# A change to a kernel

A Trainium2 kernel in raw Bass. Each change is traced through the code before it is run; then its result is given, and at the end why.

## The inputs

From the reference program:

~~~python
kernel_name = 'mk_gnn_ffn_d1_gnn_r8_933d51'
~~~

The reference program's inputs, by name, type and shape:

~~~text
x: float32 [1250, 512]
src: int32 [20000]
dst: int32 [20000]
L0_gnn_W_self: float32 [512, 512]
L0_gnn_W_neigh: float32 [512, 512]
L0_gnn_b: float32 [512]
L0_ffn_w_gate: float32 [1408, 512]
L0_ffn_w_up: float32 [1408, 512]
L0_ffn_w_down: float32 [512, 1408]
~~~

## The kernel

This version passes the check below. Parts that the changes do not touch are left out, as marked.

~~~python
from contextlib import ExitStack
import concourse.bass as bass
from concourse import mybir
F32 = mybir.dt.float32
F32R = mybir.dt.float32r
BF16 = mybir.dt.bfloat16
U16 = mybir.dt.uint16
I32 = mybir.dt.int32
ALU = mybir.AluOpType
ACT = mybir.ActivationFunctionType
P = 128
WIN = 40
# ... lines 13 to 15 left out
Q_EPS = 1e-5
SLOPE = 0.01
def gnn_ffn(nc, x, src, dst, w_self, w_neigh, bias, w_gate, w_up, w_down, out):
    N, D = x.shape
    E = src.shape[0]
    F = w_gate.shape[0]
    TP = 125
    NT = N // TP
    KD = D // P
    NF = F // P
    NC = -(-E // P)
    NCP = 160
    EPD = E // N
    STEP = P // EPD
    LEAD = (WIN - STEP) // 2
    NB = -(-N // WIN)
    assert (N, D, E, F) == (TP * NT, 512, EPD * N, 1408) and NC == 157 and WIN % STEP == 0
# ... lines 33 to 40 stand in the diff
    base = 17408
# ... lines 42 to 49 stand in the diff
    assert base <= 229368, base
    used = {"small": 0}
    def place(name, shape, dt, region, offset=0):
        return nc.alloc_sbuf_tensor_at(name, shape, dt, offset=at[region] + offset)
    def small(name, shape, dt):
        width = {F32: 4, F32R: 4, I32: 4, BF16: 2, U16: 2}[dt]
        for n in shape[1:]:
# ... lines 57 to 63 stand in the diff
    tq_d = place("tq_d", [P, KD, F], BF16, "tq_d")
# ... lines 65 to 75 stand in the diff
    assert RW == D and MAGS * RW * 4 <= HOT * NT * WIN * 2 + 96
    y_hi = place("y_hi", [TP, NT, D], F32R, "y")
    y_lo = place("y_lo", [TP, NT, D], F32R, "y", NT * D * 4)
# ... lines 79 to 85 stand in the diff
    h_lo = place("h_lo", [P, h_slots, CW], F32R, "y", h_slots * CW * 4)
    g_acc = place("g_acc", [P, 2, CW], F32, "y", 8 * CW * 4)
    u_acc = place("u_acc", [P, 2, CW], F32, "y", 10 * CW * 4)
    sg = place("sg", [P, 2, CW], F32, "y", 12 * CW * 4)
    hh = place("hh", [P, 2, CW], F32, "y", 14 * CW * 4)
    t_gu = place("t_gu", [P, 2, 2, D], F32R, "a")
    t_d = place("t_d", [P, 2, D], F32R, "a", 16 * D)
# ... lines 93 to 99 stand in the diff
    ones_r = small("ones_r", [P, 2], F32R)
    eps = small("eps", [P, 1], F32)
    iota = small("iota", [P, 512], U16)
    win0 = small("win0", [P, NCP], F32)
    dst_f = small("dst_f", [P, NCP], F32)
    src_hi = small("src_hi", [P, NCP], F32)
    src_lo = small("src_lo", [P, NCP], F32)
    key = small("key", [P, NCP], F32)
# ... lines 108 to 114 stand in the diff
    thr = small("thr", [P, 132], F32)
    bn = small("bn", [P, NT, 6], F32)
    mv = small("mv", [P, NT, 2], F32)
    sd = small("sd", [P, NT], F32)
    rs = small("rs", [P, NT], F32)
    rdeg = small("rdeg", [P, NT], F32)
# ... lines 121 to 123 left out
    mv1 = small("mv1", [P, NT, 2], F32)
    sd1 = small("sd1", [P, NT], F32)
    rs1 = small("rs1", [P, NT], F32)
# ... lines 127 to 133 stand in the diff
        bank = [ctx.enter_context(nc.psum_tensor(f"bank{i}", [P, 512], F32)) for i in range(8)]
        def bf(i):
            return bank[i][:, :].bitcast(BF16)
        def sem(name):
            return ctx.enter_context(nc.semaphore(name))
        const_done = sem("const_done")
# ... lines 140 to 142 left out
        w_neigh_in = sem("w_neigh_in")
        w_self_in = sem("w_self_in")
        bias_in = sem("bias_in")
        raw_in = [sem(f"raw_in{i}") for i in range(RAWS)]
        out_done = sem("out_done")
        prep = sem("prep")
# ... lines 149 to 156 left out
        y_ready = sem("y_ready")
        z_ready = sem("z_ready")
        yhi_done = sem("yhi_done")
        ylo_done = sem("ylo_done")
        z_out = sem("z_out")
        z_done = sem("z_done")
        src_wide = sem("src_wide")
        hot_made = sem("hot_made")
        hot_used = sem("hot_used")
        block_done = sem("block_done")
# ... lines 167 to 172 stand in the diff
        def chunks_in(slot):
            def upto(s):
# ... lines 175 to 184 left out
        loads = []
# ... lines 186 to 195 left out
        job_load = [(l, i) for l, (_, n) in enumerate(loads) for i in range(n)]
        JOBS = len(job_load)
        load_end = [sum(n for _, n in loads[:l + 1]) for l in range(len(loads))]
# ... lines 199 to 204 left out
        def raw_of(j):
            l, i = job_load[j]
            return raw[:, l % RAWS, i * P:(i + 1) * P]
# ... lines 208 to 214 stand in the diff
                return max(0, min(JOBS1, -(-JOBS1 * (s - lag + 1) // (SLOTS - 16))))
            return range(upto(slot - 1), upto(slot))
        GB, GC = 50, 32
        GK, GQ = N // GB, NCP // GC
        gen_hot = sem("gen_hot")
        gen_used = sem("gen_used")
        gen_out = sem("gen_out")
        gen_sum = sem("gen_sum")
        gen_taken = sem("gen_taken")
        deg_rows = sem("deg_rows")
        deg_row_out = sem("deg_row_out")
        deg_ready = sem("deg_ready")
        rdeg_done = sem("rdeg_done")
        n_ready = sem("n_ready")
        hsum = sem("hsum")
        leaky = sem("leaky")
        squares = sem("squares")
# ... lines 232 to 235 left out
        root1 = sem("root1")
        rstd1 = sem("rstd1")
# ... lines 238 to 250 stand in the diff
        assert NU == 3 * NF and CT[2][1] * TQ <= CW + CT[2][0] * TQ
        unit = {fc: u for u, fc in enumerate(UNITS)}
# ... lines 253 to 269 left out
        for n in range(NU + LAG):
# ... lines 271 to 275 left out
            for u in FINAL:
                if n == (u + LAG + 1 if u < NU - 3 else NU + LAG - 1):
                    for t in range(*CT[UNITS[u][1]]):
# ... lines 279 to 285 stand in the diff
                added[p] = len(added) + 1
        out_of = {t: v for v in FINAL for t in range(*CT[UNITS[v][1]])}
# ... lines 288 to 323 left out
        def nodes_of(u):
            a, b = CT[UNITS[u][1]]
            return slice(a * TQ, b * TQ)
# ... lines 327 to 417 stand in the diff
            def load_x(g):
                a, b = LN_GROUPS[g]
                rows = x[a * TP:b * TP, :].rearrange("(t p) d -> p t d", p=TP)
# ... lines 421 to 427 stand in the diff
                n = E // P - P
                sp.dma_start(e_i[0:n, 2 * i + 1, :], v[P * P:(P + n) * P].rearrange("(c e) -> c e", e=P)).then_inc(edges_in, 16)
# ... lines 430 to 436 stand in the diff
            for l, (w, n) in enumerate(loads):
                if l >= RAWS:
                    sp.wait_ge(ternary, load_end[l - RAWS])
                sp.dma_start(raw[:, l % RAWS, 0:n * P], w).then_inc(raw_in[l % RAWS], 16)
            for t, what in pieces:
                if what == "O":
                    if by_act(t, what):
                        sp.wait_ge(d_added, added[t, what])
# ... lines 445 to 450 left out
        def _(pool):
# ... lines 452 to 455 left out
            for m in (ident, ident_b):
                nc.gpsimd.affine_select(out=m[:], in_=m[:], compare_op=ALU.is_equal, fill=0.0, base=0,
                                        pattern=[[-1, P]], channel_multiplier=1).then_inc(const_done, 1)
            nc.gpsimd.iota(win0[:], pattern=[[STEP, NCP]], base=-LEAD, channel_multiplier=0,
                           allow_small_or_imprecise_dtypes=True).then_inc(const_done, 1)
            nc.gpsimd.iota(iota[:], pattern=[[1, 512]], base=0, channel_multiplier=0,
                           allow_small_or_imprecise_dtypes=True).then_inc(const_done, 1)
            nc.gpsimd.iota(blk0[:], pattern=[[GB, GK]], base=0, channel_multiplier=0,
# ... lines 464 to 489 stand in the diff
                    w = width(u)
                    pool.wait_ge(silu_done, u + 1)
# ... lines 492 to 494 left out
                    nc.gpsimd.tensor_tensor(hh[:, u % 2, 0:w], sg[:, u % 2, 0:w], u_acc[:, u % 2, 0:w], ALU.mult).then_inc(h_done, 1)
# ... lines 496 to 509 left out
        def _(act):
# ... lines 511 to 520 left out
            def batches_in(slot):
                cs = chunks_in(slot + 3)
                return [c // SB for c in cs if c % SB == 0]
            def abs_of(j):
                l, i = job_load[j]
                act.wait_ge(raw_in[l % RAWS], 16 * (l // RAWS + 1))
                if i == 0 and l >= MAGS:
                    act.wait_ge(ternary, load_end[l - MAGS])
# ... lines 529 to 535 stand in the diff
                    act.wait_ge(prep, 6)
                for b in batches_in(slot):
                    spread_src(b)
                if slot == 0:
# ... lines 540 to 542 left out
                    nc.scalar.activation(xnT[:, 0, 0:KD * TP], bank[3][:, 0:KD * TP], ACT.Copy).then_inc(xnT_done, 1)
# ... lines 544 to 546 left out
                if slot == 11:
                    layernorm_root(LN_GROUPS[3], stats, mv, sd, root)
# ... lines 549 to 557 stand in the diff
                if slot < SLOTS:
                    for j in jobs_in(slot, 6):
                        abs_of(j)
                    for k in blocks_ending(slot):
                        act.wait_ge(block_done, k + 1)
                        n = min(WIN, N - k * WIN)
                        nc.scalar.activation(
# ... lines 565 to 573 stand in the diff
            def normalize1(t):
                act.wait_ge(rstd1, 2 * t + 2)
                if t >= 2:
                    act.wait_ge(x1n_T, t - 1)
                nc.scalar.activation(xn[0:TP, t % 2, :], x_sb[:, t, :], ACT.Identity, bias=shift[0:TP, t:t + 1],
# ... lines 579 to 585 stand in the diff
            def ternary_out(f, down):
                act.wait_ge(t_ready, turn_T["T", f, down] + 1)
                if f >= 2:
                    act.wait_ge(piece_ready, index[last_of[f - 2], "D0" if down else "U3"] + 1)
                if not down:
                    nc.scalar.activation(t_gu[:, f % 2, :, :].rearrange("p a d -> p (a d)"), bf(7)[:, 0:2 * D],
                                         ACT.Sign).then_inc(t_done, 1)
# ... lines 593 to 598 stand in the diff
                act.wait_ge(leaky, n + 1)
                if n >= 1:
                    act.wait_ge(squares, n)
                nc.scalar.activation(bank[3][0:TP, :], z[:, n, :], ACT.Square, accum_out=ss[0:TP, n:n + 1]).then_inc(squares, 1)
                act.wait_ge(squares, n + 1)
# ... lines 604 to 609 left out
                else:
                    if n >= 3:
# ... lines 612 to 619 stand in the diff
                nc.scalar.activation(to, bank_of(u, what)[:, 0:width(u)], ACT.Copy, scale=nscale[:, j:j + 1]).then_inc(act_took, 1)
# ... lines 621 to 674 left out
        def _(dve):
            steps = [0]
            def link(ins):
                steps[0] += 1
                ins.then_inc(prep, 1)
                dve.wait_ge(prep, steps[0])
# ... lines 681 to 692 left out
            def reciprocals(i):
                a, b = LN_GROUPS[i]
                dve.wait_ge(root, i + 1)
# ... lines 696 to 705 stand in the diff
            reciprocals(0)
            normalize(0)
            dve.wait_ge(edges_in, 96)
            nc.vector.tensor_copy(e_f[:], e_i[:]).then_inc(prep, 1)
# ... lines 710 to 723 left out
            link(nc.vector.scalar_tensor_tensor(out=tmp[:], in0=key[:], scalar=1.0, in1=win0[:], op0=ALU.add, op1=ALU.mult))
            link(nc.vector.tensor_scalar(key[:], tmp[:], 1.0, None, ALU.subtract))
# ... lines 726 to 734 stand in the diff
                    statistics(LN_GROUPS[2])
# ... lines 736 to 749 left out
                if slot < SLOTS:
                    for c in chunks_in(slot + 1):
# ... lines 752 to 756 left out
                        if c >= HOT:
                            dve.wait_ge(hot_used, c - HOT + 1)
                        nc.vector.tensor_scalar(hot_dst[:, c % HOT, :], iota[:, 0:NT * WIN], key[:, c:c + 1], None,
# ... lines 760 to 777 stand in the diff
                nc.vector.scalar_tensor_tensor(out=z[:, t, :], in0=z[:, t, :], scalar=SLOPE, in1=z[:, t, :],
                                               op0=ALU.mult, op1=ALU.max).then_inc(leaky, 1)
            def residual(t, between=None):
# ... lines 781 to 783 left out
                nc.vector.reciprocal(inv[0:TP, t:t + 1], nrm[0:TP, t:t + 1]).then_inc(inv_done, 1)
# ... lines 785 to 793 left out
            def shift1(t):
                dve.wait_ge(root1, t + 1)
                nc.vector.reciprocal(rs1[0:TP, t:t + 1], sd1[0:TP, t:t + 1]).then_inc(rstd1, 1)
                dve.wait_ge(rstd1, 2 * t + 1)
                nc.vector.scalar_tensor_tensor(out=shift[0:TP, t:t + 1], in0=mv1[0:TP, t, 0:1], scalar=-1.0, in1=rs1[0:TP, t:t + 1],
                                               op0=ALU.mult, op1=ALU.mult).then_inc(rstd1, 1)
            def x1_low(t):
                dve.wait_ge(xhi_done, t + 1)
                nc.vector.tensor_tensor(x1_lo[:, t, 0:KD * TQ], x1_bank(t)[:, 0:KD * TQ],
                                        x1_hi[:, t, :, :].rearrange("p k s -> p (k s)").bitcast(F32),
# ... lines 804 to 819 stand in the diff
                w, k, j = width(u), int(what[1]), job_of(u, what)
                to = {"G": g_acc[:, u % 2, 0:w], "U": u_acc[:, u % 2, 0:w], "D": acc[:, k, nodes_of(u)]}[what[0]]
                dve.wait_ge(piece_ready, index[u, what] + 1)
# ... lines 823 to 840 left out
            for n in range(NU + LAG):
# ... lines 842 to 862 left out
                for t, what in pieces:
                    if what == "O" and n == turn_of[t, what] and not by_act(t, what):
                        dve.wait_ge(piece_ready, index[t, what] + 1)
                        nc.vector.tensor_tensor(x_sb[:, t, :], bank_of(t, what)[0:TP, :], x_sb[:, t, :],
                                                ALU.add).then_inc(dve_took, 1)
        @block.tensor
        def _(pe):
            def transpose_xn(t, ready, to, done, n=TP):
                pe.wait_ge(ready, t + 1)
# ... lines 872 to 877 stand in the diff
                for k, d0, w0, n in parts:
                    if c == first_chunk[k] and k >= 3:
                        pe.wait_ge(block_out, k - 2)
                    last = nc.tensor.matmul(
# ... lines 882 to 884 left out
                        start=c == first_chunk[k], stop=c == last_chunk[k], skip_group_check=True)
                    if c == last_chunk[k]:
# ... lines 887 to 893 stand in the diff
                if i == 0:
                    pe.wait_ge(xnT_done, t + 1)
# ... lines 896 to 906 stand in the diff
                    pe.wait_ge(prep, 2)
                    for e, (rows, col) in enumerate(((P, 0), (32, P), (P, NCP), (32, NCP + P))):
                        last = nc.tensor.transpose(bank[5][:, col:col + rows], e_f[0:rows, e, :], ident[0:rows, 0:rows])
                    last.then_inc(edges_T, 1)
                if slot == 5:
# ... lines 912 to 928 stand in the diff
                            last = nc.tensor.transpose(bf(7)[:, a * D + k * P:a * D + (k + 1) * P],
                                                       tq_gu[:, a * NF + f, k * P:(k + 1) * P], ident_b[:])
                else:
# ... lines 932 to 966 stand in the diff
                if through7[i - 1][0] == "T":
                    pe.wait_ge(t_done, turn_T[through7[i - 1]] + 1)
                else:
                    pe.wait_ge(xlo_done, through7[i - 1][1] + 1)
# ... lines 971 to 974 left out
            for i, (u, what) in enumerate(pieces):
                if i >= len(RING):
# ... lines 977 to 984 stand in the diff
                    for o in range(1, KD):
                        if by_act(v, f"D{o}"):
                            pe.wait_ge(d_added, added[v, f"D{o}"])
                    for k in range(KD):
                        last = nc.tensor.transpose(bank_of(u, what)[0:TP, k * P:(k + 1) * P], acc[:, k, u * TQ:u * TQ + TP], ident[:])
                    last.then_inc(piece_ready, 1)
# ... lines 991 to 1032 left out
~~~

## The check

Each version is built for the chip and then run in the instruction-level simulator with its race detector on. The run must end, and the outputs must be finite and agree with the reference within bounds. A version can fail by a data race, a semaphore race, a deadlock, NaN or inf, wrong values, a read of memory that it has not written, or a refusal by the build. The simulator fills memory that was never written with NaN and refuses most reads of bytes that still belong to an earlier tile.

## Change 1, to the kernel above

~~~diff
--- before.py
+++ after.py
@@ -33,8 +33,9 @@
     HOT = 5
     RW = 4 * P
     RAWS = 4
-    ROW = [(0, 418), (418, 416), (834, 416)]
-    ROW_BANK = [2, 3, 1]
+    DEG = [(0, 3), (3, 6), (6, NT)]
+    DEG_SLOT = [36, 57]
+    DEG_COL = 500
     TQ = 126
     CT = [(0, 3), (3, 6), (6, NT)]
     CW = 512
@@ -42,8 +43,8 @@
     at = {}
     for name, size in (
         ("x", NT * D * 4), ("tq_gu", 2 * NF * D * 2), ("tq_d", KD * F * 2), ("xz", NT * D * 4), ("raw", RAWS * RW * 4),
-        ("w", KD * 2 * D * 4), ("hot", HOT * NT * WIN * 2 + 96), ("y", 2 * NT * D * 4), ("a", NT * N * 4),
-        ("xn", 2 * D * 4), ("small", 12288),
+        ("w_n", KD * D * 4), ("hot", HOT * NT * WIN * 2 + 96), ("w_s", KD * D * 4), ("y", 2 * NT * D * 4), ("a", NT * N * 4),
+        ("xn", 2 * D * 4), ("small", 13184),
     ):
         at[name] = base
         base += -(-size // 32) * 32
@@ -57,7 +58,7 @@
             width *= n
         o = used["small"]
         used["small"] = o + -(-width // 32) * 32
-        assert used["small"] <= 12288, 0
+        assert used["small"] <= 13184, 0
         return place(name, shape, dt, "small", o)
     x_sb = place("x_sb", [TP, NT, D], F32, "x")
     tq_gu = place("tq_gu", [P, 2 * NF, D], BF16, "tq_gu")
@@ -65,11 +66,11 @@
     xnT = place("xnT", [P, NT, D], F32, "xz")
     z = place("z", [TP, NT, D], F32, "xz")
     raw = place("raw", [P, RAWS, RW], F32, "raw")
-    w_sb = place("w_sb", [P, KD, 2 * D], F32, "w")
+    w_n = place("w_n", [P, KD, D], F32, "w_n")
+    w_s = place("w_s", [P, KD, D], F32, "w_s")
     hot_dst = place("hot_dst", [P, HOT, NT * WIN], BF16, "hot")
     SB, SBS = 8, 3
     hot_src = place("hot_src", [P, SBS, SB, P], BF16, "tq_d")
-    deg_row = place("deg_row", [2, N], F32, "w")
     MAGS = 2
     mag_early = place("mag_early", [P, MAGS, RW], F32, "y", (2 * NT - MAGS) * D * 4)
     mag_late = place("mag_late", [P, MAGS, RW], F32, "hot")
@@ -79,7 +80,7 @@
     a_t = place("a_t", [TP, NT, N], F32R, "a")
     e_i = place("e_i", [P, 4, P], I32, "a")
     e_f = place("e_f", [P, 4, P], F32, "a", 4 * P * 4)
-    x1_hi = place("x1_hi", [P, NT, KD, TQ], F32R, "w")
+    x1_hi = place("x1_hi", [P, NT, KD, TQ], F32R, "w_n")
     x1_lo = place("x1_lo", [P, NT, KD * P], F32R, "xz")
     h_slots = 4
     h_hi = place("h_hi", [P, h_slots, CW], F32R, "y")
@@ -93,7 +94,8 @@
     acc = place("acc", [P, KD, NT * TQ], F32, "a", 24 * D)
     d_one = place("d_one", [P, 3, 2, CW], F32, "a", 32512)
     assert 24 * D + KD * NT * TQ * 4 <= 32512 and 32512 + 6 * CW * 4 <= NT * N * 4
-    assert 16 * CW * 4 <= at["a"] - at["y"] and NT * KD * TQ * 4 <= at["y"] - at["w"]
+    assert 16 * CW * 4 <= at["a"] - at["y"] and NT * KD * TQ * 4 <= at["y"] - at["w_n"]
+    assert 4 * KD * TQ * 4 <= at["hot"] - at["w_n"] and 6 * KD * TQ * 4 <= at["w_s"] - at["w_n"]
     ident = small("ident", [P, P], F32)
     ident_b = small("ident_b", [P, P], BF16)
     ones = small("ones", [P, P], F32)
@@ -108,7 +110,6 @@
     tmp = small("tmp", [P, NCP], F32)
     inside = small("inside", [P, 1], F32)
     flag = small("flag", [P, 1], I32)
-    good = small("good", [P, 1], F32)
     bias_b = small("bias_b", [P, D], F32)
     absum = small("absum", [P, 132], F32)
     nscale = small("nscale", [P, 132], F32)
@@ -127,7 +128,7 @@
     shift = small("shift", [P, NT], F32)
     hot_gen = place("hot_gen", [P, NT * 50], BF16, "hot")
     src_gen = place("src_gen", [P, P], BF16, "hot", 1024)
-    deg_sum = small("deg_sum", [P, NT], F32)
+    deg_row = small("deg_row", [2, DEG_COL], F32)
     blk0 = small("blk0", [P, 25], F32)
     xn = place("xn", [TQ, 2, D], F32, "xn")
     with ExitStack() as ctx:
@@ -167,6 +168,7 @@
         block_out = sem("block_out")
         abs_done = sem("abs_done")
         scales = sem("scales")
+        nscales = sem("nscales")
         ternary = sem("ternary")
         SLOTS = 8 * NT
         FIRST = 6
@@ -208,7 +210,10 @@
         def mag_of(j):
             l, i = job_load[j]
             return (mag_early if l < LOADS1 else mag_late)[:, l % MAGS, i * P:(i + 1) * P]
-        LOADS1 = 2 * NF + 3
+        Z1 = list(range(0, NT, 2))
+        Z2 = list(range(1, NT, 2))
+        z_place = {t: i for i, t in enumerate(Z1 + Z2)}
+        LOADS1 = 15
         JOBS1 = load_end[LOADS1 - 1]
         def jobs_in(slot, lag):
             def upto(s):
@@ -238,13 +243,12 @@
         normed1 = sem("normed1")
         x1n_T = sem("x1n_T")
         def x1_bank(t):
-            return bank[4 + t % 2 if t < 7 else 7]
+            return bank[t % 2 if t < 7 else 7]
         xhi_done = sem("xhi_done")
         xlo_done = sem("xlo_done")
-        NL = len(loads) - LOADS1
-        def down_jobs(n):
-            lo, hi = (LOADS1 + max(0, min(NL, 3 * i // 2)) for i in (n, n + 1))
-            return range(load_end[lo - 1], load_end[hi - 1])
+        def late_jobs(i):
+            l = LOADS1 + i
+            return range(load_end[l - 1], load_end[l]) if LOADS1 <= l < len(loads) else range(0)
         UNITS = [(0, 0), (0, 1), (1, 0), (1, 1), (0, 2), (1, 2)]
         UNITS += [(f, c) for f in range(2, NF - 2) for c in range(3)] + [(f, c) for c in (2, 0, 1) for f in (NF - 2, NF - 1)]
         NU = len(UNITS)
@@ -279,7 +283,7 @@
                         pieces.append((t, "O"))
                         turn_of[t, "O"] = n
         index = {p: i for i, p in enumerate(pieces)}
-        RING = [2, 6, 0, 1, 5, 3, 4]
+        RING = [2, 6, 1, 0, 4, 3, 5]
         added = {}
         for p in pieces:
             if by_act(*p) and (p[1] == "O" or p[1][0] == "D" and UNITS[p[0]][0]):
@@ -327,91 +331,80 @@
         def job_of(u, what):
             f, k = UNITS[u][0], int(what[1])
             return {"G": KD * f + k, "U": KD * (NF + f) + k, "D": 2 * KD * NF + down_order.index((k, f))}[what[0]]
-        def general_dve(dve):
-            any_outside = dve.value_load(flag[0:1, 0:1])
+        def general_dve(dve, any_outside):
             with dve.If(any_outside):
                 dve.wait_ge(block_out, NB)
                 dve.wait_ge(hot_used, NC - 1)
                 dve.sem_inc(gen_out, 1)
-                dve.sem_inc(gen_taken, 1)
-                for sweep in range(2):
+                with dve.Fori(0, GK) as k:
                     with dve.Fori(0, GQ) as q:
-                        with dve.Fori(0, GK) as k:
-                            cs = bass.ds(q * GC, GC)
-                            dve.drain()
-                            dve.wait_ge(gen_sum, 1 + (sweep * GQ + q) * NT)
-                            nc.vector.tensor_scalar(tmp[:, 0:GC], dst_f[:, cs], blk0[:, bass.ds(k, 1)], None, ALU.subtract)
-                            dve.drain()
-                            nc.vector.tensor_scalar(win0[:, 0:GC], tmp[:, 0:GC], 0.0, None, ALU.is_ge)
-                            dve.drain()
-                            nc.vector.scalar_tensor_tensor(out=win0[:, 0:GC], in0=tmp[:, 0:GC], scalar=float(GB - 1),
-                                                           in1=win0[:, 0:GC], op0=ALU.is_le, op1=ALU.mult)
-                            nc.vector.scalar_tensor_tensor(out=key[:, 0:GC], in0=src_hi[:, cs], scalar=float(GB),
-                                                           in1=tmp[:, 0:GC], op0=ALU.mult, op1=ALU.add)
-                            dve.drain()
-                            nc.vector.scalar_tensor_tensor(out=tmp[:, 0:GC], in0=key[:, 0:GC], scalar=1.0, in1=win0[:, 0:GC],
-                                                           op0=ALU.add, op1=ALU.mult)
-                            dve.drain()
-                            nc.vector.tensor_scalar(key[:, 0:GC], tmp[:, 0:GC], 1.0, None, ALU.subtract)
-                            dve.drain()
-                            nc.vector.tensor_copy(tmp[:, 0:GC], src_lo[:, cs])
-                            dve.drain()
-                            done = ((sweep * GQ + q) * GK + k) * GC
-                            for j in range(GC):
-                                dve.wait_ge(gen_used, 1 + done + j)
-                                nc.vector.tensor_scalar(src_gen[:, 0:TP], iota[:, 0:TP], tmp[:, j:j + 1], None, ALU.is_equal)
-                                nc.vector.tensor_scalar(hot_gen[:, 0:NT * GB], iota[:, 0:NT * GB], key[:, j:j + 1], None,
-                                                        ALU.is_equal).then_inc(gen_hot, 1)
-                            dve.wait_ge(gen_used, 1 + done + GC)
-                            for s in range(NT):
-                                last = nc.vector.tensor_scalar(a_t[:, s, bass.ds(k * GB, GB)], bank[7][0:TP, s * GB:(s + 1) * GB],
-                                                               1.0, None, ALU.mult)
-                            last.then_inc(gen_out, 1)
-                        for t in range(NT):
-                            dve.wait_ge(gen_sum, 1 + (sweep * GQ + q) * NT + t + 1)
-                            if sweep == 0:
-                                nc.vector.tensor_copy(tmp[0:TP, 0:1], bank[6][0:TP, 0:1])
-                                dve.drain()
-                                nc.vector.tensor_tensor(deg_sum[0:TP, t:t + 1], deg_sum[0:TP, t:t + 1], tmp[0:TP, 0:1],
-                                                        ALU.add).then_inc(gen_taken, 1)
-                            else:
-                                nc.vector.scalar_tensor_tensor(out=z[:, t, :], in0=bank[6][0:TP, :], scalar=deg_sum[0:TP, t:t + 1],
-                                                               in1=z[:, t, :], op0=ALU.mult, op1=ALU.add).then_inc(gen_taken, 1)
-                    if sweep == 0:
+                        cs = bass.ds(q * GC, GC)
                         dve.drain()
-                        nc.vector.tensor_scalar(rdeg[0:TP, :], deg_sum[0:TP, :], 1.0, None, ALU.max)
+                        nc.vector.tensor_scalar(tmp[:, 0:GC], dst_f[:, cs], blk0[:, bass.ds(k, 1)], None, ALU.subtract)
                         dve.drain()
-                        nc.vector.reciprocal(deg_sum[0:TP, :], rdeg[0:TP, :])
+                        nc.vector.tensor_scalar(win0[:, 0:GC], tmp[:, 0:GC], 0.0, None, ALU.is_ge)
                         dve.drain()
-        def general_pe(pe):
-            any_outside = pe.value_load(flag[0:1, 0:1])
+                        nc.vector.scalar_tensor_tensor(out=win0[:, 0:GC], in0=tmp[:, 0:GC], scalar=float(GB - 1),
+                                                       in1=win0[:, 0:GC], op0=ALU.is_le, op1=ALU.mult)
+                        nc.vector.scalar_tensor_tensor(out=key[:, 0:GC], in0=src_hi[:, cs], scalar=float(GB),
+                                                       in1=tmp[:, 0:GC], op0=ALU.mult, op1=ALU.add)
+                        dve.drain()
+                        nc.vector.scalar_tensor_tensor(out=tmp[:, 0:GC], in0=key[:, 0:GC], scalar=1.0, in1=win0[:, 0:GC],
+                                                       op0=ALU.add, op1=ALU.mult)
+                        dve.drain()
+                        nc.vector.tensor_scalar(key[:, 0:GC], tmp[:, 0:GC], 1.0, None, ALU.subtract)
+                        dve.drain()
+                        nc.vector.tensor_copy(tmp[:, 0:GC], src_lo[:, cs])
+                        dve.drain()
+                        done = (k * GQ + q) * GC
+                        for j in range(GC):
+                            dve.wait_ge(gen_used, 1 + done + j)
+                            nc.vector.tensor_scalar(src_gen[:, 0:TP], iota[:, 0:TP], tmp[:, j:j + 1], None, ALU.is_equal)
+                            nc.vector.tensor_scalar(hot_gen[:, 0:NT * GB], iota[:, 0:NT * GB], key[:, j:j + 1], None,
+                                                    ALU.is_equal).then_inc(gen_hot, 1)
+                    dve.wait_ge(gen_used, 1 + (k + 1) * (GQ * GC))
+                    for s in range(NT):
+                        last = nc.vector.tensor_scalar(a_t[:, s, bass.ds(k * GB, GB)], bank[7][0:TP, s * GB:(s + 1) * GB],
+                                                       1.0, None, ALU.mult)
+                    last.then_inc(gen_out, 1)
+                for c, (a, b) in enumerate(DEG[:2]):
+                    dve.wait_ge(gen_sum, c + 1)
+                    nc.vector.tensor_copy(deg_row[:, 0:(b - a) * TP], bank[7][0:2, 0:(b - a) * TP]).then_inc(gen_taken, 1)
+                dve.wait_ge(gen_sum, 3)
+        def degree_row(c):
+            a, b = DEG[c]
+            n = (b - a) * TP + (b - a) % 2
+            for s in range(NT):
+                last = nc.tensor.matmul(bank[7][0:2, 0:n], ones_r[0:TP, :], a_t[:, s, a * TP:a * TP + n],
+                                        start=s == 0, stop=s == NT - 1)
+            return last
+        def degree_columns(c):
+            a, b = DEG[c]
+            for t in range(a, b):
+                last = nc.tensor.matmul(bank[7][0:TP, DEG_COL + t:DEG_COL + t + 1], deg_row[0:1, (t - a) * TP:(t - a + 1) * TP],
+                                        ones[0:1, 0:1], start=True, stop=True, skip_group_check=True)
+            return last
+        def general_pe(pe, any_outside):
             with pe.If(any_outside):
-                pe.wait_ge(z_done, NT)
-                pe.wait_ge(ylo_done, NT)
+                pe.wait_ge(deg_row_out, 2)
                 pe.sem_inc(gen_used, 1)
-                pe.sem_inc(gen_sum, 1)
-                for sweep in range(2):
-                    with pe.Fori(0, GQ) as q:
-                        with pe.Fori(0, GK) as k:
-                            done = ((sweep * GQ + q) * GK + k) * GC
-                            pe.wait_ge(gen_out, 1 + (sweep * GQ + q) * GK + k)
-                            for j in range(GC):
-                                pe.wait_ge(gen_hot, done + j + 1)
-                                nc.tensor.matmul(bank[7][0:TP, 0:NT * GB], src_gen[:, 0:TP], hot_gen[:, 0:NT * GB],
-                                                 start=j == 0, stop=j == GC - 1).then_inc(gen_used, 1)
-                        pe.wait_ge(gen_out, 1 + (sweep * GQ + q + 1) * GK)
-                        for t in range(NT):
-                            pe.wait_ge(gen_taken, 1 + (sweep * GQ + q) * NT + t)
-                            if sweep == 0:
-                                for s in range(NT):
-                                    last = nc.tensor.matmul(bank[6][0:TP, 0:2], a_t[:, s, t * TP:(t + 1) * TP], ones_r[0:TP, :],
-                                                            start=s == 0, stop=s == NT - 1)
-                            else:
-                                for s in range(NT):
-                                    for y in (y_hi, y_lo):
-                                        last = nc.tensor.matmul(bank[6][0:TP, :], a_t[:, s, t * TP:(t + 1) * TP], y[:, s, :],
-                                                                start=s == 0 and y is y_hi, stop=s == NT - 1 and y is y_lo)
-                            last.then_inc(gen_sum, 1)
+                with pe.Fori(0, GK) as k:
+                    pe.wait_ge(gen_out, 1 + k)
+                    for j in range(GC):
+                        pe.wait_ge(gen_hot, k * (GQ * GC) + j + 1)
+                        nc.tensor.matmul(bank[7][0:TP, 0:NT * GB], src_gen[:, 0:TP], hot_gen[:, 0:NT * GB],
+                                         start=j == 0, stop=False, skip_group_check=True).then_inc(gen_used, 1)
+                    with pe.Fori(1, GQ) as q:
+                        for j in range(GC):
+                            pe.wait_ge(gen_hot, (k * GQ + q) * GC + j + 1)
+                            nc.tensor.matmul(bank[7][0:TP, 0:NT * GB], src_gen[:, 0:TP], hot_gen[:, 0:NT * GB],
+                                             start=False, stop=False, skip_group_check=True).then_inc(gen_used, 1)
+                pe.wait_ge(gen_out, 1 + GK)
+                for c in range(2):
+                    degree_row(c).then_inc(gen_sum, 1)
+                    pe.wait_ge(gen_taken, c + 1)
+                    last = degree_columns(c)
+                last.then_inc(gen_sum, 1)
         block = ctx.enter_context(nc.Block())
         @block.sync
         def _(sp):
@@ -421,7 +414,7 @@
                 sp.dma_start(x_sb[0:112, a:b, :], rows[0:112]).then_inc(x_in[g], 16)
                 sp.dma_start(x_sb[112:TP, a:b, :], rows[112:TP]).then_inc(x_in[g], 16)
             load_x(0)
-            sp.dma_start(w_sb[:, :, 0:D], w_neigh.rearrange("(k p) n -> p k n", p=P)).then_inc(w_neigh_in, 16)
+            sp.dma_start(w_n[:], w_neigh.rearrange("(k p) n -> p k n", p=P)).then_inc(w_neigh_in, 16)
             sp.wait_ge(const_done, 1)
             for i, v in enumerate((src, dst)):
                 sp.dma_start(e_i[:, 2 * i, :], v[0:P * P].rearrange("(c e) -> c e", e=P)).then_inc(edges_in, 16)
@@ -430,7 +423,7 @@
                 sp.dma_start(e_i[n:n + 1, 2 * i + 1, 0:E - (P + n) * P],
                              v[(P + n) * P:E].rearrange("(c e) -> c e", c=1)).then_inc(edges_in, 16)
             load_x(1)
-            sp.dma_start(w_sb[:, :, D:2 * D], w_self.rearrange("(k p) n -> p k n", p=P)).then_inc(w_self_in, 16)
+            sp.dma_start(w_s[:], w_self.rearrange("(k p) n -> p k n", p=P)).then_inc(w_self_in, 16)
             load_x(2)
             load_x(3)
             sp.dma_start(bias_b[:, :], bias.rearrange("(a n) -> a n", a=1).to_broadcast([P, D])).then_inc(bias_in, 16)
@@ -464,26 +457,26 @@
                            allow_small_or_imprecise_dtypes=True).then_inc(const_done, 1)
             nc.gpsimd.memset(ones[:], 1.0).then_inc(const_done, 1)
             nc.gpsimd.memset(eps[:], LN_EPS).then_inc(const_done, 1)
-            nc.gpsimd.memset(deg_sum[:], 0.0).then_inc(const_done, 1)
             nc.gpsimd.memset(xn[:], 0.0).then_inc(const_done, 1)
             def scales_of(l):
                 js = slice(load_end[l] - loads[l][1], load_end[l])
                 pool.wait_ge(abs_done, load_end[l])
                 nc.gpsimd.tensor_scalar(thr[:, js], absum[:, js], 0.5 / P, 0.5 * Q_EPS, ALU.mult, ALU.add).then_inc(scales, 1)
-                nc.gpsimd.tensor_scalar(nscale[:, js], absum[:, js], 1.0 / P, Q_EPS, ALU.mult, ALU.add).then_inc(scales, 1)
-            for slot in range(SLOTS + 8):
-                t, i = divmod(slot, 8)
-                for j in jobs_in(slot, 7):
-                    l, g = job_load[j]
-                    if g == loads[l][1] - 1:
-                        scales_of(l)
-                if i == 4 and 1 <= t <= NT:
-                    if t == 1:
-                        pool.wait_ge(bias_in, 16)
-                    pool.wait_ge(z_out, t)
-                    nc.gpsimd.tensor_tensor(z[:, t - 1, :], z[:, t - 1, :], bias_b[0:TP, :], ALU.add).then_inc(z_done, 1)
-            for l in range(LOADS1, len(loads)):
+            def add_bias(t):
+                pool.wait_ge(z_out, z_place[t] + 1)
+                nc.gpsimd.tensor_tensor(z[:, t, :], z[:, t, :], bias_b[0:TP, :], ALU.add).then_inc(z_done, 1)
+            for l in range(LOADS1):
                 scales_of(l)
+            pool.wait_ge(bias_in, 16)
+            add_bias(0)
+            for n in range(NT):
+                for l in range(LOADS1 + 3 * n, min(LOADS1 + 3 * n + 3, len(loads))):
+                    if l == LOADS1 + 3 * n + 2:
+                        add_bias(n + 1)
+                    scales_of(l)
+                if LOADS1 + 3 * n + 2 >= len(loads) and n + 1 < NT:
+                    add_bias(n + 1)
+            nc.gpsimd.tensor_scalar(nscale[:, 0:JOBS], absum[:, 0:JOBS], 1.0 / P, Q_EPS, ALU.mult, ALU.add).then_inc(nscales, 1)
             for n in range(NU + LAG):
                 if 1 <= n < NU:
                     u = n - 1
@@ -529,7 +522,14 @@
                 if j == JOBS1:
                     act.wait_ge(rdeg_done, 1)
                 nc.scalar.activation(mag_of(j), raw_of(j), ACT.Abs, accum_out=absum[:, j:j + 1]).then_inc(abs_done, 1)
-            act.wait_ge(const_done, 12)
+            def z_from_bank(t):
+                act.wait_ge(z_ready, z_place[t] + 1)
+                nc.scalar.activation(z[:, t, :], bank[6][0:TP, :], ACT.Copy).then_inc(z_out, 1)
+            def degree_out(c):
+                n = (DEG[c][1] - DEG[c][0]) * TP
+                act.wait_ge(deg_rows, c + 1)
+                nc.scalar.activation(deg_row[:, 0:n], bank[7][0:2, 0:n], ACT.Copy).then_inc(deg_row_out, 1)
+            act.wait_ge(const_done, 11)
             for slot in range(SLOTS + 8):
                 t, i = divmod(slot, 8)
                 if slot == FIRST - 3:
@@ -549,9 +549,8 @@
                 if i == 1 and 1 <= t <= NT:
                     act.wait_ge(y_ready, t)
                     nc.scalar.activation(y_hi[:, t - 1, :], bank[4 + (t - 1) % 2][0:TP, :], ACT.Copy).then_inc(yhi_done, 1)
-                if i == 2 and 1 <= t <= NT:
-                    act.wait_ge(z_ready, t)
-                    nc.scalar.activation(z[:, t - 1, :], bank[6 + (t - 1) % 2][0:TP, :], ACT.Copy).then_inc(z_out, 1)
+                if i == 2 and t - 1 in Z1:
+                    z_from_bank(t - 1)
                 if i == 5 and t + 1 < NT:
                     act.wait_ge(xn_T, t + 2)
                     nc.scalar.activation(xnT[:, t + 1, 0:KD * TP], bank[3][:, 0:KD * TP], ACT.Copy).then_inc(xnT_done, 1)
@@ -565,9 +564,8 @@
                             a_t[:, :, k * WIN:k * WIN + n],
                             bank[k % 3][0:TP, 0:NT * WIN].rearrange("p (s d) -> p s d", d=WIN)[:, :, 0:n],
                             ACT.Copy).then_inc(block_out, 1)
-            for c, (s0, n) in enumerate(ROW):
-                act.wait_ge(deg_rows, c + 1)
-                nc.scalar.activation(deg_row[:, s0:s0 + n], bank[ROW_BANK[c]][0:2, 0:n], ACT.Copy).then_inc(deg_row_out, 1)
+                    if slot - 1 in DEG_SLOT:
+                        degree_out(DEG_SLOT.index(slot - 1))
             def root_of(t):
                 act.wait_ge(stats1, t + 1)
                 nc.scalar.activation(sd1[0:TP, t:t + 1], mv1[0:TP, t:t + 1, 1], ACT.Sqrt, bias=eps[0:TP, :]).then_inc(root1, 1)
@@ -579,7 +577,7 @@
                                      scale=rs1[0:TP, t:t + 1]).then_inc(normed1, 1)
             def x1_high(t):
                 act.wait_ge(x1n_T, t + 1)
-                if t == 8:
+                if t == 4:
                     act.wait_ge(ternary, JOBS)
                 nc.scalar.activation(x1_hi[:, t, :, :].rearrange("p k s -> p (k s)"), x1_bank(t)[:, 0:KD * TQ],
                                      ACT.Copy).then_inc(xhi_done, 1)
@@ -593,6 +591,8 @@
                 else:
                     nc.scalar.activation(t_d[:, f % 2, :], bf(7)[:, 0:D], ACT.Sign).then_inc(t_done, 1)
             for n in range(NT):
+                for j in late_jobs(3 * n):
+                    abs_of(j)
                 if n == NT - 1:
                     act.wait_ge(n_ready, NT)
                     ternary_out(0, 0)
@@ -612,8 +612,15 @@
                         x1_high(n - 3)
                     if n >= 2:
                         normalize1(n - 2)
-                for j in down_jobs(n):
+                for j in late_jobs(3 * n + 1):
                     abs_of(j)
+                if n < len(Z2):
+                    z_from_bank(Z2[n])
+                if n == 0:
+                    degree_out(2)
+                for j in late_jobs(3 * n + 2):
+                    abs_of(j)
+            act.wait_ge(nscales, 1)
             def take(u, what, to):
                 act.wait_ge(piece_ready, index[u, what] + 1)
                 j = job_of(u, what)
@@ -696,10 +703,10 @@
                 nc.vector.reciprocal(rs[0:TP, a:b], sd[0:TP, a:b]).then_inc(rstd, 1)
                 dve.wait_ge(rstd, i + 1)
             def ternary_of(j):
-                dve.wait_ge(scales, 2 * job_load[j][0] + 2)
+                dve.wait_ge(scales, job_load[j][0] + 1)
                 nc.vector.scalar_tensor_tensor(out=tq_of(j), in0=mag_of(j), scalar=thr[:, j:j + 1], in1=raw_of(j),
                                                op0=ALU.is_gt, op1=ALU.mult).then_inc(ternary, 1)
-            dve.wait_ge(const_done, 12)
+            dve.wait_ge(const_done, 11)
             nc.vector.tensor_copy(ones_r[:], ones[:, 0:2]).then_inc(prep, 1)
             steps[0] += 1
             statistics(LN_GROUPS[0])
@@ -726,9 +733,8 @@
             reciprocals(1)
             normalize(1)
             dve.wait_ge(edges_T, 2)
-            nc.vector.tensor_scalar(good[:], bank[5][:, 2 * NCP:2 * NCP + 1], float(E), None, ALU.is_equal).then_inc(prep, 1)
-            nc.vector.tensor_scalar(flag[:], bank[5][:, 2 * NCP:2 * NCP + 1], float(E), None, ALU.is_lt).then_inc(prep, 1)
-            steps[0] += 2
+            link(nc.vector.tensor_scalar(flag[:], bank[5][:, 2 * NCP:2 * NCP + 1], float(E), None, ALU.is_lt))
+            any_outside = dve.value_load(flag[0:1, 0:1])
             for slot in range(SLOTS + 8):
                 t, i = divmod(slot, 8)
                 if slot == 5:
@@ -760,18 +766,18 @@
                                                 ALU.is_equal).then_inc(hot_made, 1)
                 for j in jobs_in(slot, 10):
                     ternary_of(j)
-            general_dve(dve)
-            dve.wait_ge(deg_ready, 1)
-            nc.vector.tensor_scalar(rdeg[0:TP, :], bank[2][0:TP, 0:NT], 1.0, None, ALU.max).then_inc(rdeg_done, 1)
-            dve.wait_ge(rdeg_done, 1)
-            nc.vector.reciprocal(rs[0:TP, :], rdeg[0:TP, :]).then_inc(rdeg_done, 1)
-            dve.wait_ge(rdeg_done, 2)
-            nc.vector.tensor_scalar(rdeg[0:TP, :], rs[0:TP, :], good[0:TP, :], None, ALU.mult).then_inc(rdeg_done, 1)
-            dve.wait_ge(rdeg_done, 3)
+            general_dve(dve, any_outside)
+            def inverse_degrees(a, b, columns, step):
+                dve.wait_ge(deg_ready, columns)
+                nc.vector.tensor_scalar(rs[0:TP, a:b], bank[7][0:TP, DEG_COL + a:DEG_COL + b], 1.0, None, ALU.max).then_inc(rdeg_done, 1)
+                dve.wait_ge(rdeg_done, step + 1)
+                nc.vector.reciprocal(rdeg[0:TP, a:b], rs[0:TP, a:b]).then_inc(rdeg_done, 1)
+                dve.wait_ge(rdeg_done, step + 2)
+            inverse_degrees(0, DEG[1][1], 2, 0)
             def neighbour_sum(t):
                 dve.wait_ge(n_ready, t + 1)
                 dve.wait_ge(z_done, t + 1)
-                nc.vector.scalar_tensor_tensor(out=z[:, t, :], in0=bank[t % 2][0:TP, :], scalar=rdeg[0:TP, t:t + 1],
+                nc.vector.scalar_tensor_tensor(out=z[:, t, :], in0=bank[4 + t % 2][0:TP, :], scalar=rdeg[0:TP, t:t + 1],
                                                in1=z[:, t, :], op0=ALU.mult, op1=ALU.add).then_inc(hsum, 1)
             def leak(t):
                 dve.wait_ge(hsum, t + 1)
@@ -804,16 +810,23 @@
                                         ALU.subtract).then_inc(xlo_done, 1)
             for n in range(NT):
                 neighbour_sum(n)
+                for j in late_jobs(3 * n - 1):
+                    ternary_of(j)
                 if n >= 1:
                     residual(n - 1, between=n)
                 else:
                     leak(n)
+                for j in late_jobs(3 * n):
+                    ternary_of(j)
                 if n >= 2:
                     shift1(n - 2)
                 if n >= 4:
                     x1_low(n - 4)
-                for j in down_jobs(n - 1):
+                for j in late_jobs(3 * n + 1):
                     ternary_of(j)
+                if n == 2:
+                    inverse_degrees(DEG[2][0], DEG[2][1], 3, 2)
+            dve.wait_ge(nscales, 1)
             shift1(NT - 2)
             x1_low(6)
             def take(u, what):
@@ -872,6 +885,11 @@
                 for k in range(KD):
                     last = nc.tensor.transpose(to[:, k * n:(k + 1) * n], xn[0:n, t % 2, k * P:(k + 1) * P], ident[0:n, 0:n])
                 last.then_inc(done, 1)
+            def own_product(t, k):
+                last = nc.tensor.matmul(bank[6][0:TP, :], xnT[:, t, k * TP:(k + 1) * TP], w_s[:, k, :],
+                                        start=k == 0, stop=k == KD - 1)
+                if k == KD - 1:
+                    last.then_inc(z_ready, 1)
             def add_chunk(c):
                 pe.wait_ge(hot_made, c + 1)
                 parts = window(c)
@@ -887,7 +905,7 @@
                         last.then_inc(block_done, 1)
                     elif (k, d0, w0, n) == parts[-1]:
                         last.then_inc(hot_used, 1)
-            pe.wait_ge(const_done, 12)
+            pe.wait_ge(const_done, 11)
             transpose_xn(0, normed, bank[3], xn_T)
             for slot in range(SLOTS):
                 t, i = divmod(slot, 8)
@@ -896,11 +914,12 @@
                     if t == 0:
                         pe.wait_ge(w_neigh_in, 16)
                     if t == 1:
-                        pe.wait_ge(prep, 14)
+                        pe.wait_ge(prep, 13)
+                        any_outside = pe.value_load(flag[0:1, 0:1])
                     if t >= 2:
                         pe.wait_ge(ylo_done, t - 1)
-                if i == 4 and t >= 2:
-                    pe.wait_ge(z_out, t - 1)
+                if i == 4 and t in Z1 and t:
+                    pe.wait_ge(z_out, z_place[t])
                 if slot == 4:
                     pe.wait_ge(w_self_in, 16)
                 if slot == 1:
@@ -912,17 +931,27 @@
                     pe.wait_ge(prep, 9)
                     nc.tensor.matmul(bank[5][:, 2 * NCP:2 * NCP + 1], ones[:], inside[:], start=True, stop=True).then_inc(edges_T, 1)
                 k, half = i % 4, i // 4
-                to = bank[(6 if half else 4) + t % 2]
-                last = nc.tensor.matmul(to[0:TP, :], xnT[:, t, k * TP:(k + 1) * TP], w_sb[:, k, half * D:(half + 1) * D],
-                                        start=k == 0, stop=k == KD - 1)
-                if k == KD - 1:
-                    last.then_inc(z_ready if half else y_ready, 1)
+                if half == 0:
+                    last = nc.tensor.matmul(bank[4 + t % 2][0:TP, :], xnT[:, t, k * TP:(k + 1) * TP], w_n[:, k, :],
+                                            start=k == 0, stop=k == KD - 1)
+                    if k == KD - 1:
+                        last.then_inc(y_ready, 1)
+                elif t in Z1:
+                    own_product(t, k)
                 if i == 4 and t + 1 < NT:
                     transpose_xn(t + 1, normed, bank[3], xn_T)
                 for c in chunks_in(slot):
                     add_chunk(c)
+                if slot in DEG_SLOT:
+                    c = DEG_SLOT.index(slot)
+                    pe.wait_ge(block_out, -(-DEG[c][1] * TP // WIN))
+                    degree_row(c).then_inc(deg_rows, 1)
+                if slot - 3 in DEG_SLOT:
+                    c = DEG_SLOT.index(slot - 3)
+                    pe.wait_ge(deg_row_out, c + 1)
+                    degree_columns(c).then_inc(deg_ready, 1)
             def ternary_in(f, down):
-                pe.wait_ge(ternary, JOBS if down else JOBS1)
+                pe.wait_ge(ternary, JOBS if down else 2 * NF * KD)
                 if not down:
                     for a in range(2):
                         for k in range(KD):
@@ -932,35 +961,37 @@
                     for o in range(KD):
                         last = nc.tensor.transpose(bf(7)[:, o * P:(o + 1) * P], tq_d[:, o, f * P:(f + 1) * P], ident_b[:])
                 last.then_inc(t_ready, 1)
-            general_pe(pe)
-            pe.wait_ge(prep, 1)
-            for c, (s0, n) in enumerate(ROW):
-                pe.wait_ge(block_out, NB if c == len(ROW) - 1 else max(-(-(s0 + n) // WIN), NB - 2))
-                for s in range(NT):
-                    last = nc.tensor.matmul(bank[ROW_BANK[c]][0:2, 0:n], ones_r[0:TP, :], a_t[:, s, s0:s0 + n],
-                                            start=s == 0, stop=s == NT - 1)
-                last.then_inc(deg_rows, 1)
-            pe.wait_ge(ylo_done, NT)
+            general_pe(pe, any_outside)
             for n in range(NT):
+                pe.wait_ge(block_out, min(NB, -(-(n + 1) * TP // WIN)))
                 if n >= 2:
                     pe.wait_ge(hsum, n - 1)
-                if n == 1:
-                    pe.wait_ge(deg_row_out, len(ROW))
-                    for t in range(NT):
-                        last = nc.tensor.matmul(bank[2][0:TP, t:t + 1], deg_row[0:1, t * TP:(t + 1) * TP], ones[0:1, 0:1],
-                                                start=True, stop=True, skip_group_check=True)
-                    last.then_inc(deg_ready, 1)
                 for s in range(NT):
+                    if n == 0:
+                        pe.wait_ge(ylo_done, s + 1)
                     for y in (y_hi, y_lo):
-                        last = nc.tensor.matmul(bank[n % 2][0:TP, :], a_t[:, s, n * TP:(n + 1) * TP], y[:, s, :],
+                        last = nc.tensor.matmul(bank[4 + n % 2][0:TP, :], a_t[:, s, n * TP:(n + 1) * TP], y[:, s, :],
                                                 start=s == 0 and y is y_hi, stop=s == NT - 1 and y is y_lo)
                 last.then_inc(n_ready, 1)
+                if n < len(Z2):
+                    t = Z2[n]
+                    pe.wait_ge(z_out, z_place[t])
+                    for k in range(KD):
+                        own_product(t, k)
+                if n == 0:
+                    pe.wait_ge(block_out, NB)
+                    pe.wait_ge(rdeg_done, 1)
+                    degree_row(2).then_inc(deg_rows, 1)
+                if n == 1:
+                    pe.wait_ge(deg_row_out, 3)
+                    degree_columns(2).then_inc(deg_ready, 1)
                 if 3 <= n:
                     t = n - 3
                     if t >= 2:
                         pe.wait_ge(xlo_done, t - 1)
                     transpose_xn(t, normed1, x1_bank(t), x1n_T, TQ)
                 if n == NT - 2:
+                    pe.wait_ge(rdeg_done, 4)
                     ternary_in(0, 0)
             def through_bank7(e):
                 i = through7.index(e)
@@ -977,8 +1008,8 @@
                     old = pieces[i - len(RING)]
                     pe.wait_ge(took_sem(*old), took[old])
                 else:
-                    pe.wait_ge(*{2: (rdeg_done, 1), 6: (z_out, NT), 0: (hsum, NT - 1), 1: (hsum, NT), 5: (xlo_done, 6),
-                                 3: (squares, NT), 4: (xlo_done, 7)}[RING[i]])
+                    pe.wait_ge(*{2: (block_out, NB), 6: (z_out, NT), 0: (xlo_done, 7), 1: (xlo_done, 6), 4: (hsum, NT - 1),
+                                 3: (squares, NT), 5: (hsum, NT)}[RING[i]])
                 if what == "O":
                     v = out_of[u]
                     pe.wait_ge(dve_took, took[v, "D0"])
~~~

### Trace

1. Hunks in order.
 - ROW/ROW_BANK become DEG, DEG_SLOT [36,57] and DEG_COL 500.
 - Region "w" splits into w_n and w_s, with hot between them; small grows to 13184.
 - w_sb becomes w_n and w_s; x1_hi moves to w_n; deg_row moves to small; good and deg_sum go.
 - Semaphore nscales is new; LOADS1 is 15; Z1/Z2/z_place and late_jobs are new.
 - x1_bank becomes banks 0/1; RING is permuted.
 - The general path has one sweep, with the flag loaded early.
 - Pool, Act, DVE and PE loops: bank 6 alone for z, bank 7 for degrees, banks 4/5 for neighbour sums, waits re-counted (const_done 11, prep 13).

2. SBUF bytes. NT=10, N=1250, D=512. 17408 +20480 x =37888; +22528=60416; +11264=71680; +20480=92160; +8192 raw=100352; w_n to 108544; hot 4096 to 112640; w_s to 120832; y 40960 to 161792; a 50016 to 211808; xn to 215904; small to 229088. The limit is 229368. Inside small the visible tensors, with deg_row's 2016, come to 12928. Three tensors are left out and 256 bytes remain for them; three [P,NT] ones take 192. That closes only if they have that shape; those lines are not shown.

3. x1_hi overlay. Each t takes 2016 bytes. t=0..3 end at 8064, inside w_n. t=4,5 end at 12096, inside hot, guarded by `if t == 4: act.wait_ge(ternary, JOBS)`. t=6 upward lies over w_s, first written at Act n=9. All own products end at PE n=4 and Act has waited their z_ready in `z_from_bank`. w_n's last reader is the y product, whose y_ready Act has waited. Closed.

4. xnT and z share bytes slot by slot. Odd t now keep xnT until phase two. z[:,1] is written only after z_ready 6, raised by the last own product of t=1, and the y product of t=1 is earlier on PE. MATMULs complete in order, as the Trainium skill's TensorE page states. x1_lo(t) comes after residual(t). Closed.

5. Bank 6 and z counts. z_place: 0,2,4,6,8 give 0..4; 1,3,5,7,9 give 5..9. PE at t=8 waits z_out 4; at n=0 for t=1 it waits z_out 5; at n=4 for t=9 it waits 9. Act raises them in that order. Pool adds bias in t order 0..9: add_bias(1) waits z_out 6, add_bias(9) waits 10, so `z_done >= t+1` means z[t].

6. Pool trips. There are 88 gate/up jobs plus 44 down ones, taken as 34 loads (loads' construction is left out). n=0: l=15,16, add_bias(1), 17. n=6: l=33, then add_bias(7). n=7, 8: add_bias(8), add_bias(9). scales rises once per load, matching `job_load[j][0] + 1`. nscale is now written once, and Act and DVE wait nscales before the takes.

7. Does the late abs/ternary chain lock? Abs of index i needs ternary i-2.
 - Act 3n needs 3n-2, at the end of DVE n-1.
 - Act 3n+1 needs 3n-1, after neighbour_sum(n).
 - Act 3n+2 needs 3n, after residual(n-1), which needs leak and squares that Act issues earlier.
 - DVE at n=0 calls late_jobs(-1), which is empty.
 - n=0: load 15 waits rdeg_done 1, load 16 ternary of 14, load 17 ternary of 15 (DVE n=0). z_from_bank(1) and degree_out(2) wait PE n=0, which waits only ylo_done, z_out 5, block_out and rdeg_done 1.
 - Last: i=18 is Act n=6 and DVE n=6; x1_high(4) is Act n=7. No cycle.

8. mag_late over hot_dst: does rdeg_done 1 prove PE has read the last hot tiles? deg_ready 2, which it follows, does not by itself, since that comes at slot 60. Act, however, has waited every `block_done, k + 1` before its phase two, and the final block ends with chunk 156. Closed. mag_early's last ternary is now at slot 72 (ceil(60·63/64)=60), earlier than the old 73, so y_lo[8] is no more exposed. Down ternaries start at DVE n=2, after n_ready 3, so those over hot_src come no earlier.

9. Degree bank 7. Slot 36: `block_out` 10 covers columns 0..399, read 0..375. Slot 57: 19 covers 0..759, read 375..750. The last blocks needed end with chunks 51 and 96, around slots 30 and 52 at an even spread (the chunk schedule is left out), so PE does not wait on its own later work. Rows use columns 0..499, sums 500..509; start clears bits, not data. deg_row is rewritten for c=1 after deg_rows 2, which follows degree_columns(0) on PE. DVE reads 500..505 after deg_ready 2; degree_row(2) waits rdeg_done 1. Columns 506..509 are read after deg_ready 3, and ternary_in waits rdeg_done 4. rdeg_done steps 1,2,3,4 match step 0 and 2. Operand legality: 376 and 500 are even counts; start 375·4 is a multiple of the element size.

10. Banks 4/5 in phase two. The first matmul at n=0 writes bank 4, holding y(8), after only `ylo_done, s + 1` = 1; the loop gave 8, while y(8) needs 9. Is it ordered? Act's y_hi(8) is at its slot 73; the first chunk of block 31 waits block_out 29, raised around Act slot 75. y_lo(8) is a DVE op shortly after, and PE has waited `hot_made, c + 1` for the last chunks, made by DVE later in its FIFO queue. The y_lo slot is left out, but with chunks running near slot 79 the order stands. Bank 5 at n=1 follows ylo_done 10. Later reuse waits hsum n-1.

11. Banks 0/1 for x1: block_out NB is waited at n=0 and the first transpose is at n=3; reuse waits xlo_done t-1. RING firsts: 1 after x1_low(5) = 6, 0 after x1_low(6) = 7, 4 hsum 9, 5 hsum 10. Piece 3 now waits xlo_done 7. x1_low(6) needs nscales, shift1(8) with root1 9, and xhi_done 7 from Act n=9. None visibly needs a piece; root_of's call site is left out.

12. Counts: one const_done increment (deg_sum) leaves, 12 to 11; one prep (good) leaves, 14 to 13 with flag last. PE waits prep 13 before value_load and before y(1) overwrites bank 5; ones_r is covered too. DVE's load follows link's wait.

13. General path. gen_used 1+(k+1)·160, gen_hot and gen_out 1+k agree on both sides; gen_sum 1,2,3 and gen_taken 1,2 alternate without a cycle, and a degree result lands in 500..505 before DVE goes on.

14. Weighing: no certain fault appears. The riskiest new access is the n=0 write to bank 4 over y(8); it is closed by the late `hot_made` waits rather than by its own ylo_done wait. A race there would be the likeliest miss, then a stall at xlo_done 7. The forecast is a pass.

Verdict before the run: it passes the check (chance of passing: 77 in 100).

### Result

The version passed the check.

## Why change 1 passed

A near version failed with a data race:

~~~text
PsumBankConflict: PSUM bank conflict (core 0): PE WRITE(bank7) and the earlier DVE READ(bank7) both use PSUM bank 7, partitions 0-31, and nothing orders them: the earlier instruction is DVE instruction #295 and engine PE is only synchronized with DVE instructions through #294.
Prior Instruction I-2883 : DVE TensorScalarPtr wait:S[deg_ready]>=2 out=[dt.float32@rs_99_set:[[10, 125], [1, 6]]] in=[dt.float32@bank7_set+500:[[512, 125], [1, 6]], 1] op0=AluOpType.max reverse0=False op1=AluOpType.bypass reverse1=False apply_transpose=False is_tensor_scalar_addr=False is_scalar_tensor_tensor=False is_tensor_tensor_scan=False negate_second_output=False  update:S[rdeg_done]++1
[cut]
~~~

From that version to this one (the hunks that bear on the fault; 5 others are left out):

~~~diff
--- before.py
+++ after.py
@@ -974,4 +981,5 @@
                 if n == 0:
                     pe.wait_ge(block_out, NB)
+                    pe.wait_ge(rdeg_done, 1)
                     degree_row(2).then_inc(deg_rows, 1)
                 if n == 1:
~~~

The easiest place to break was bank 7 at n=0. DVE reads degree sums from `bank[7][0:TP, DEG_COL + a:DEG_COL + b]`, columns 500 to 505, after deg_ready 2. PE then reuses the bank's columns 0 to 499 in `degree_row(2)`. The columns are disjoint, but the bank and partitions 0-31 are shared.

The near version had no `pe.wait_ge(rdeg_done, 1)` there. Its message names DVE `TensorScalarPtr` waiting `deg_ready` >= 2 and reading `bank7_set+500`. The printed part of the message names no PE instruction. Outside the general path, `degree_row(2)` is PE's first write to bank 7 after `degree_columns(1)` raises deg_ready to 2, and the printed hunk adds only that wait just before it. PE's other waits at n=0 (block_out, ylo_done, z_out 5) do not follow that read: the message says PE was synchronized with DVE only through #294, and the read is #295. The read's own increment `.then_inc(rdeg_done, 1)` is what the added wait meets. The five other hunks are not shown.

The deciding rule is that two engines may not access one bank in one quadrant at once, whatever the columns. The Trainium skill's PSUM page states it and the message applies it. Columns 506 to 509 are covered later by `pe.wait_ge(rdeg_done, 4)` before `ternary_in(0, 0)`. A chip run of this version was not run.

The trace in hindsight. The forecast was right. Step 9 decided it: "degree_row(2) waits rdeg_done 1" is the line whose absence failed the near version, and it also placed the rdeg_done 4 wait. No step that bears on the result was false. Step 3 is loose in one place: x1_hi for t=6 begins at byte 12096, so its first 192 bytes lie in hot rather than over w_s, where the ternary wait at t == 4 already covers them. The weighing put bank 4 over y(8) first, although the wait that a run showed to be needed was the bank 7 one. Step 2 rested on three left-out small tensors, and the build accepted the space. Steps 8, 9 and 10 leaned on the left-out chunk schedule, step 10 also on the y_lo slot, and step 11 on root_of's call site. The pass settles those doubts for the simulator only.

To carry over. When results are packed into spare columns of a PSUM bank that another engine keeps reusing, check that every later write to that bank in the same quadrant is ordered after the last read, as here by a wait that its increment or that of a later compute instruction of the reading engine meets, even where the columns are disjoint.
